# Rescheduling the shared PSUM bank (output projection against max-row transpose), the FFN up/gate and down slots, and moving the FFN input evacuation from the vector to the scalar engine

A Trainium2 kernel in raw Bass, reviewed for correctness before it was run.

## The reference

~~~python
import numpy as np
import jax
import jax.numpy as jnp
def _softmax(x, axis=-1):
    return jax.nn.softmax(x, axis=axis)
def _gelu(x):
    return jax.nn.gelu(x, approximate=True)
def _silu(x):
    return jax.nn.silu(x)
def _sigmoid(x):
    return jax.nn.sigmoid(x)
def _layernorm(x, axis=-1, eps=1e-05):
    m = jnp.mean(x, axis=axis, keepdims=True)
    v = jnp.var(x, axis=axis, keepdims=True)
    return (x - m) / jnp.sqrt(v + eps)
def _scatter_add(tgt, idx, src, axis=0):
    return tgt.at[idx].add(src)
def _segment_sum(src, seg, n):
    return jax.ops.segment_sum(src, seg, n)
kernel_name = 'mk_flamingo_gated_d1_seqx_r4_5eb448'
def setup_inputs(seed: int=0):
    np.random.seed(seed)
    _w = jnp.asarray
    def _rec_inputs():
        import jax
        import jax.numpy as jnp
        _rk = jax.random.key(seed)
        x = -0.0002928 + 1 * jax.random.normal(jax.random.fold_in(_rk, 1), (16, 128, 512), jnp.float32)
        _lenS = 128 - jax.random.randint(jax.random.fold_in(_rk, 7), (16,), 0, max(1, 128 // 4) + 1, jnp.int32)
        _lenS2 = 128 - jax.random.randint(jax.random.fold_in(_rk, 8), (16,), 0, max(1, 128 // 4) + 1, jnp.int32)
        _ctx_2048P = jax.random.normal(jax.random.fold_in(_rk, 11), (16, 16, 512), jnp.float32)
        _ctx_2048c = jax.random.dirichlet(jax.random.fold_in(_rk, 511), 0.3 * jnp.ones((16,), jnp.float32), (16, 128))
        _ctx_2048t = jnp.einsum('bsk,bkd->bsd', _ctx_2048c, _ctx_2048P)
        _ctx_2048t = _ctx_2048t * jax.lax.rsqrt(jnp.mean(jnp.square(_ctx_2048t)) + 1e-12) * 0.953939
        ctx_2048 = -1.39393e-06 + 0.999914 * (_ctx_2048t + 0.3 * jax.random.normal(jax.random.fold_in(_rk, 611), (16, 128, 512), jnp.float32))
        _g = jax.random.normal(jax.random.fold_in(_rk, 9001), (2, 1), jnp.float32)
        _g = jnp.sign(_g) * jnp.maximum(jnp.abs(_g), 1.0) + (_g == 0) * 1.0
        g_xattn = _g[0]
        g_ffn = _g[1]
        return (x, ctx_2048, g_xattn, g_ffn)
    x, ctx_2048, g_xattn, g_ffn = _rec_inputs()
    def _L0_xattn_setup():
        import math
        import jax, jax.numpy as jnp
        import numpy as np
        N_HEADS = 8
        CHANNELS = 128
        K_CH = CHANNELS // N_HEADS
        THETA = 10000.0
        def _rope_freqs(length, dim):
            inv_freq = 1.0 / THETA ** (jnp.arange(0, dim, 2, dtype=jnp.float32) / dim)
            f = jnp.arange(length, dtype=jnp.float32)[:, None] * inv_freq[None, :]
            return jnp.concatenate([f, f], axis=-1)
        def _apply_rotary(pos, t):
            half = t.shape[-1] // 2
            rot = jnp.concatenate([-t[..., half:], t[..., :half]], axis=-1)
            return t * jnp.cos(pos) + rot * jnp.sin(pos)
        def _proj(inp, W, b):
            return jnp.einsum('oc,bct->bot', W, inp) + b[None, :, None]
        key = jax.random.key(seed)
        ks = jax.random.split(key, 10)
        B, C, T = (4, CHANNELS, 512)
        bound = math.sqrt(6.0 / (C + C))
        def w(k):
            return jax.random.uniform(k, (C, C), jnp.float32, -bound, bound)
        return {'x': jax.random.normal(ks[0], (B, C, T), jnp.float32), 'c': jax.random.normal(ks[1], (B, C, T), jnp.float32), 'Wq': w(ks[2]), 'bq': jnp.zeros((C,), jnp.float32), 'Wk': w(ks[3]), 'bk': jnp.zeros((C,), jnp.float32), 'Wv': w(ks[4]), 'bv': jnp.zeros((C,), jnp.float32), 'Wo': w(ks[5]), 'bo': jnp.zeros((C,), jnp.float32)}
    _L0_xattn_all = _L0_xattn_setup()
    _L0_xattn_in = {k: v for k, v in _L0_xattn_all.items() if k in ('Wq', 'bq', 'Wk', 'bk', 'Wv', 'bv', 'Wo', 'bo')}
    del _L0_xattn_all
    def _L0_ffn_setup():
        import jax, jax.numpy as jnp
        import numpy as np
        D_MODEL = 512
        D_EXPERT = 2048
        EPS = 1e-08
        def ternary_quant(w):
            scale = jnp.mean(jnp.abs(w)) + EPS
            q = jnp.clip(jnp.round(w / scale), -1.0, 1.0) * scale
            return w + jax.lax.stop_gradient(q - w)
        key = jax.random.key(seed)
        k_x, k_up, k_gate, k_down = jax.random.split(key, 4)
        std_in = 1.0 / np.sqrt(D_MODEL)
        std_exp = 1.0 / np.sqrt(D_EXPERT)
        return {'x': jax.random.normal(k_x, (4, 512, D_MODEL), dtype=jnp.float32), 'W_up': jax.random.normal(k_up, (D_EXPERT, D_MODEL), dtype=jnp.float32) * std_in, 'W_gate': jax.random.normal(k_gate, (D_EXPERT, D_MODEL), dtype=jnp.float32) * std_in, 'W_down': jax.random.normal(k_down, (D_MODEL, D_EXPERT), dtype=jnp.float32) * std_exp}
    _L0_ffn_all = _L0_ffn_setup()
    _L0_ffn_in = {k: v for k, v in _L0_ffn_all.items() if k in ('W_up', 'W_gate', 'W_down')}
    del _L0_ffn_all
    return {'x': x, 'ctx_2048': ctx_2048, 'g_xattn': g_xattn, 'g_ffn': g_ffn, 'L0_xattn_Wq': _L0_xattn_in['Wq'], 'L0_xattn_bq': _L0_xattn_in['bq'], 'L0_xattn_Wk': _L0_xattn_in['Wk'], 'L0_xattn_bk': _L0_xattn_in['bk'], 'L0_xattn_Wv': _L0_xattn_in['Wv'], 'L0_xattn_bv': _L0_xattn_in['bv'], 'L0_xattn_Wo': _L0_xattn_in['Wo'], 'L0_xattn_bo': _L0_xattn_in['bo'], 'L0_ffn_W_up': _L0_ffn_in['W_up'], 'L0_ffn_W_gate': _L0_ffn_in['W_gate'], 'L0_ffn_W_down': _L0_ffn_in['W_down']}
def reference(x, ctx_2048, g_xattn, g_ffn, L0_xattn_Wq, L0_xattn_bq, L0_xattn_Wk, L0_xattn_bk, L0_xattn_Wv, L0_xattn_bv, L0_xattn_Wo, L0_xattn_bo, L0_ffn_W_up, L0_ffn_W_gate, L0_ffn_W_down):
    import jax
    import jax.numpy as jnp
    def _L0_xattn_ref(x, c, Wq, bq, Wk, bk, Wv, bv, Wo, bo):
        import math
        import jax, jax.numpy as jnp
        import numpy as np
        N_HEADS = 8
        CHANNELS = 128
        K_CH = CHANNELS // N_HEADS
        THETA = 10000.0
        def _rope_freqs(length, dim):
            inv_freq = 1.0 / THETA ** (jnp.arange(0, dim, 2, dtype=jnp.float32) / dim)
            f = jnp.arange(length, dtype=jnp.float32)[:, None] * inv_freq[None, :]
            return jnp.concatenate([f, f], axis=-1)
        def _apply_rotary(pos, t):
            half = t.shape[-1] // 2
            rot = jnp.concatenate([-t[..., half:], t[..., :half]], axis=-1)
            return t * jnp.cos(pos) + rot * jnp.sin(pos)
        def _proj(inp, W, b):
            return jnp.einsum('oc,bct->bot', W, inp) + b[None, :, None]
        b, _, t_t = x.shape
        t_s = c.shape[2]
        q_emb = _rope_freqs(t_t, K_CH)
        k_emb = _rope_freqs(t_s, K_CH)
        def split_heads(t):
            return t.reshape(b, N_HEADS, K_CH, t.shape[2]).transpose(0, 1, 3, 2)
        q = split_heads(_proj(x, Wq, bq))
        k = split_heads(_proj(c, Wk, bk))
        v = split_heads(_proj(c, Wv, bv))
        q = _apply_rotary(q_emb, q)
        k = _apply_rotary(k_emb, k)
        scores = jnp.einsum('bhtc,bhsc->bhts', q, k) / math.sqrt(K_CH)
        p_attn = jax.nn.softmax(scores, axis=-1)
        out = jnp.einsum('bhts,bhsc->bhtc', p_attn, v)
        out = out.transpose(0, 1, 3, 2).reshape(b, N_HEADS * K_CH, t_t)
        return _proj(out, Wo, bo)
    def _L0_ffn_ref(x, W_up, W_gate, W_down):
        import jax, jax.numpy as jnp
        import numpy as np
        D_MODEL = 512
        D_EXPERT = 2048
        EPS = 1e-08
        def ternary_quant(w):
            scale = jnp.mean(jnp.abs(w)) + EPS
            q = jnp.clip(jnp.round(w / scale), -1.0, 1.0) * scale
            return w + jax.lax.stop_gradient(q - w)
        wu = ternary_quant(W_up)
        wg = ternary_quant(W_gate)
        wd = ternary_quant(W_down)
        up = jnp.einsum('bsd,ed->bse', x, wu)
        gate = jnp.einsum('bsd,ed->bse', x, wg)
        hidden = jax.nn.silu(up) * gate
        return jnp.einsum('bse,de->bsd', hidden, wd)
    x = x + jnp.tanh(g_xattn[0]) * _L0_xattn_ref(_layernorm(x, axis=-1), ctx_2048, L0_xattn_Wq, L0_xattn_bq, L0_xattn_Wk, L0_xattn_bk, L0_xattn_Wv, L0_xattn_bv, L0_xattn_Wo, L0_xattn_bo)
    x = x + jnp.tanh(g_ffn[0]) * _L0_ffn_ref(_layernorm(x, axis=-1), L0_ffn_W_up, L0_ffn_W_gate, L0_ffn_W_down)
    return x
_drawn_inputs = setup_inputs
def setup_inputs(seed=0):
    import zlib
    import numpy as np
    out = dict(_drawn_inputs(seed))
    spreads = {'L0_xattn_bq': (0.0, 0.431),
     'L0_xattn_bk': (0.0, 0.8),
     'L0_xattn_bv': (0.0, 0.1),
     'L0_xattn_bo': (0.0, 0.1)}
    factors = {}
    for name, (base, spread) in spreads.items():
        noise = np.random.default_rng([zlib.crc32(name.encode()), seed]).standard_normal(out[name].shape)
        drawn = base * np.exp(spread * noise) if base else spread * noise
        out[name] = jnp.asarray(drawn.astype(out[name].dtype))
    for name, factor in factors.items():
        out[name] = (out[name] * factor).astype(out[name].dtype)
    return out
~~~

## The kernel before

This version passed the check below.

Parts that the change does not touch are left out, as marked.

~~~python
import numpy as np
import concourse.bass as bass
from concourse import mybir
from contextlib import ExitStack
BATCH, CH, SEQ = 16, 128, 512
HEADS = 8
HD = CH // HEADS
EXPERT = 2048
P = 128
TT = SEQ // P
ET = EXPERT // P
GROUP = HEADS // 2
PAIR = 2
PAIRS = BATCH // PAIR
TILES = HEADS * TT
QUADS = TILES // GROUP
QK_SCALE = 16.0
SHIFT = QK_SCALE * QK_SCALE
XN_SCALE = 2048.0
HID_SCALE = 16.0
LAG = 6
SMALL = 5 * CH + 5
MAGIC = 1.5 * 2.0 ** 23
SHIFT_ROW = 96
LN_EPS = 1e-5
TERNARY_EPS = 1e-8
S_OT1, S_OBACK, S_ROW1, S_WO = 4, 7, 8, 9
S_QPROJ, S_KPROJ, S_VPROJ, S_XT0, S_XT1, S_OT0, S_ROW0 = 11, 13, 15, 17, 19, 22, 24
W_ABS_AT = ((-2, 16), (-1, 17), (0, 28))
W_SUM_AT = ((-2, 21), (-1, 21), (1, 1))
W_SCALE_AT = ((-2, 22), (-1, 22), (1, 2))
W_ROUND_AT = ((-2, 24), (-1, 24), (1, 4))
W_QUANT_AT = ((-1, 6), (0, 8), (1, 16))
S_FFN = 20
def flamingo_block(nc, x, ctxt, attn_weights, rotary, wupT, wgateT, wdownT, out):
    f32, f16 = mybir.dt.float32, mybir.dt.float16
    ALU, ACT, AX = mybir.AluOpType, mybir.ActivationFunctionType, mybir.AxisListType
    ctx = ExitStack()
    with ctx:
        def sb(name, shape, dt=f32):
            return ctx.enter_context(nc.sbuf_tensor(name, shape, dt))
        def sem(name):
            return ctx.enter_context(nc.semaphore(name))
        arena = sb("arena", [P, 16384])
        stage_a = arena[:, 0:8192]
        stage_b = arena[:, 8192:16384]
        w_up = sb("w_up", [P, TT, EXPERT], f16)
        w_gate = sb("w_gate", [P, TT, EXPERT], f16)
        w_down = arena[:, 12288:16384].bitcast(f16).rearrange("p (t d) -> p t d", t=ET)
        hid = arena[:, 0:4096].bitcast(f16).rearrange("p (e l r) -> p e l r", e=ET, l=2)
        x1_res = arena[:, 4096:5120].rearrange("p (b t) -> p b t", b=PAIR)
        y_out = arena[:, 5120:6144].rearrange("p (b t) -> p b t", b=PAIR)
        xT = arena[:, 6144:7168].bitcast(f16).rearrange("p (t l r) -> p t l r", t=TT, l=2)
        th = arena[:, 7168:7680].rearrange("p (b r) -> p b r", b=2)
        hu = arena[:, 7680:7936]
# ... lines 56 to 65 left out
        q_hl, k_hl = sb("q_hl", [P, 2, SEQ], f16), sb("k_hl", [P, 2, SEQ], f16)
        v_sb = [sb(f"v_sb{i}", [P, TT, HEADS, 2 * HD]) for i in range(2)]
        o_raw = sb("o_raw", [P, 2, SEQ])
        o_tok = sb("o_tok", [P, TT, CH])
        o_ch = sb("o_ch", [P, SEQ])
        attn = sb("attn", [P, SEQ])
# ... lines 72 to 80 left out
        ones = sb("ones", [P, P])
        maxima = sb("maxima", [P, TILES])
        max16 = sb("max16", [P, TILES], f16)
        max_row = [sb(f"max_row{i}", [16, P], f16) for i in range(2)]
        rec = sb("rec", [P, 2, 16])
# ... lines 86 to 97 left out
        q_scr = nc.dram_tensor("q_scr", [2, P, SEQ], f16, kind="Internal").ap()
        k_scr = nc.dram_tensor("k_scr", [2, P, SEQ], f16, kind="Internal").ap()
        def bank(name):
            return ctx.enter_context(nc.psum_tensor(name, [P, 512], f32))
# ... lines 102 to 113 left out
        abs_done, wsum_ready, wscale_done, winv_done = (sem(n) for n in ("abs_done", "wsum_ready", "wscale_done", "winv_done"))
        rounded, clipped_above, quant_done = sem("rounded"), sem("clipped_above"), sem("quant_done")
        xin_loaded = [sem("xin_loaded0"), sem("xin_loaded1")]
        cin_loaded = [sem("cin_loaded0"), sem("cin_loaded1")]
# ... lines 118 to 125 left out
        st_loaded = [sem("st_loaded0"), sem("st_loaded1")]
        mx_ready, mx_done, max16_done, maxT_ready, max_row_done = (sem(n) for n in ("mx_ready", "mx_done", "max16_done", "maxT_ready", "max_row_done"))
        row_loaded = [sem("row_loaded0"), sem("row_loaded1")]
        st_ready, exp_done, pv_done, o_copied = (sem(n) for n in ("st_ready", "exp_done", "pv_done", "o_copied"))
        oT_ready, rec_done, o_tok_done, ob_ready, o_ch_done = (sem(n) for n in ("oT_ready", "rec_done", "o_tok_done", "ob_ready", "o_ch_done"))
        wo_ready, attn_done, x1_done = sem("wo_ready"), sem("attn_done"), sem("x1_done")
        bn2_done, mv2_done, rstd2_step, xn2_done, xhi_done, xlo_done = (sem(n) for n in ("bn2_done", "mv2_done", "rstd2_step", "xn2_done", "xhi_done", "xlo_done"))
        xT_ready, xT_done = sem("xT_ready"), sem("xT_done")
        ug_ready, tanh_done, hu_done, hb_done, hhi_done, hlo_done = (sem(n) for n in ("ug_ready", "tanh_done", "hu_done", "hb_done", "hhi_done", "hlo_done"))
        x1_moved, y_ready, y_done = sem("x1_moved"), sem("y_ready"), sem("y_done")
        out_written = [sem("out_written0"), sem("out_written1")]
        passed = sem("passed")
        block = ctx.enter_context(nc.Block())
        def wait(eng, s, value, total=None):
            if isinstance(value, int):
                if total is not None:
                    value = min(value, total)
                if value <= 0:
                    return
            eng.wait_ge(s, value)
        def carry_wait(eng):
            eng.sem_inc(passed, 1)
        def exists(b, count=BATCH):
            return not isinstance(b, int) or 0 <= b < count
        def is_at(b, n):
            return isinstance(b, int) and b == n
        def pairs(eng, iteration, last=PAIRS - 2):
            for p in (-1, 0, 1):
                for e in range(PAIR):
                    iteration(p, e)
            with eng.Fori(2, last + 1) as p:
                for e in range(PAIR):
                    iteration(p, e)
            for p in range(last + 1, PAIRS + 2):
                for e in range(PAIR):
                    iteration(p, e)
        def up_gate_span(S):
            n = 6 * (S - S_FFN)
            return range(max(n, 0), max(min(n + 6, 16 * ET), 0))
        def ffn_tile_at(S):
            done = [n // 16 for n in up_gate_span(S) if n % 16 == 15]
            return done[0] if done else None
        @block.tensor
        def _(pe):
            MM, TR = nc.tensor.matmul, nc.tensor.transpose
            def weight_sum(m):
                pe.wait_ge(consts_set, 2)
                pe.wait_ge(abs_done, 4 * (m + 1))
                if m:
                    pe.wait_ge(wscale_done, m)
                MM(ff_ps[0][:, 0:4], ones[:, :], asum[:, m, :], start=True, stop=True).then_inc(wsum_ready, 1)
            def iteration(p, e):
                b = PAIR * p + e
                for s in range(TILES):
                    S = TILES * e + s
                    if exists(b):
                        if s == 0:
                            wait(pe, row_loaded[0], 16 * (b + 1))
                        if s == TILES // 2:
                            wait(pe, row_loaded[1], 16 * (b + 1))
                        h, j = GROUP * (s // 16) + s % 4, (s % 16) // 4
                        wait(pe, exp_done, TILES * b + s - 1)
                        MM(st_ps[s % 2][:, :], k_st[e][0:SHIFT_ROW + 1, h, P * j:P * j + P], q_st[e][0:SHIFT_ROW + 1, h, :],
                           start=True, stop=True).then_inc(st_ready, 1)
                    mb, m = (b, s + TILES - LAG) if s < LAG else (b + 1, s - LAG)
                    me = e if s < LAG else 1 - e
                    if exists(mb):
                        if m == 0 and (is_at(mb, 0) or is_at(mb, 1)):
                            pe.wait_ge(consts_set, 6)
                            pe.wait_ge(rows_zero, 4)
                        if m == 0:
                            wait(pe, st_loaded[me], 128 * (p + 2 if e else p + 1))
                        h, j = m // TT, m % TT
                        wait(pe, mx_done, TILES * mb + m - 1)
                        MM(mx_ps[m % 2][:, :], q_st[me][0:SHIFT_ROW, h, P * j:P * j + P],
                           k_st[me][0:SHIFT_ROW, h, :], start=True, stop=True).then_inc(mx_ready, 1)
                    if exists(p - 1, PAIRS):
                        for n in up_gate_span(S):
                            t, r = n // 16, n % 16
                            if n == 0:
                                wait(pe, xT_done, 2 * p)
                                if is_at(p, 1):
                                    pe.wait_ge(quant_done, 24)
                            if n == 0:
                                wait(pe, y_done, 2 * (p - 1) - 1)
                            if n == 16:
                                wait(pe, y_done, 2 * (p - 1))
                            if r == 0:
                                wait(pe, hb_done, ET * (p - 1) + t - 1)
                            w, c = (w_up, 0) if r < 8 else (w_gate, 256)
                            k, hl = (r % 8) // 2, r % 2
                            mm = MM(ff_ps[t % 2][:, c:c + 256], w[:, k, P * t:P * t + P], xT[:, k, hl, :],
                                    start=(r % 8 == 0), stop=(r % 8 == 7))
                            if r == 15:
                                mm.then_inc(ug_ready, 1)
                    if exists(p - 2, PAIRS) and S < 16:
                        for n in range(4 * S, 4 * S + 4):
                            i, t, hl = n // 32, (n % 32) // 2, n % 2
                            if n % 32 == 0:
                                wait(pe, hb_done, ET * (p - 1))
                            if i == 0 and hl == 0:
                                wait(pe, hlo_done, ET * (p - 2) + t + 1)
                            mm = MM(ff_ps[i][:, :], hid[:, t, hl, P * i:P * i + P], w_down[:, t, :],
                                    start=(n % 32 == 0), stop=(n % 32 == 31))
                        if n % 32 == 31:
                            mm.then_inc(y_ready, 1)
                    qb_, k = (b, (s - 5) // 4) if s >= 5 else (b - 1, QUADS - 1)
                    if s % 4 == 1 and exists(qb_):
                        ve = e if s >= 5 else 1 - e
                        g, j = k // 4, k % 4
                        wait(pe, exp_done, TILES * qb_ + 4 * k + 4)
                        if k == 0:
                            wait(pe, v_done, qb_ + 1)
                            if is_at(qb_, 0):
                                pe.wait_ge(v_ones, 2)
                        if k % 4 == 0:
                            wait(pe, o_copied, 2 * qb_ + g)
                        for a in range(GROUP):
                            mm = MM(pv_ps[32 * a:32 * a + 32, :], v_sb[ve][:, j, GROUP * g + a, :],
                                    probs[:, (4 * k + a) % 8, :], start=(j == 0), stop=(j == TT - 1))
                        mm.then_inc(pv_done, 1)
                    if (s == S_OT1 and exists(b - 1)) or (s == S_OT0 and exists(b)):
                        ob, g = (b - 1, 1) if s == S_OT1 else (b, 0)
                        wait(pe, o_copied, 2 * ob + g + 1)
                        if g:
                            wait(pe, o_tok_done, 2 * ob + g)
                            wait(pe, max_row_done, 2 * (ob + 1) + 1, 2 * BATCH)
                        else:
                            wait(pe, v_done, b + 2, BATCH)
                            wait(pe, attn_done, b)
                            if e == 0:
                                wait(pe, xT_done, 2 * p)
                        for j in range(TT):
                            mm = TR(misc[:, P * j:P * j + P], o_raw[:, g, P * j:P * j + P], ident[:, :])
                        mm.then_inc(oT_ready, 1)
                    if s == S_OBACK and exists(b - 1):
                        wait(pe, o_tok_done, 2 * b)
                        for j in range(TT):
                            mm = TR(misc[:, P * j:P * j + P], o_tok[:, j, :], ident[:, :])
                        mm.then_inc(ob_ready, 1)
                    if (s == S_ROW1 and exists(b)) or (s == S_ROW0 and exists(b + 1)):
                        rb, half = (b, 1) if s == S_ROW1 else (b + 1, 0)
                        wait(pe, max16_done, 2 * rb + half + 1)
                        if half:
                            wait(pe, o_ch_done, b)
                            wait(pe, max_row_done, 2 * b + 1)
                        else:
                            wait(pe, o_tok_done, 2 * b + 1)
                            wait(pe, v_done, b + 2, BATCH)
                        TR(misc16[0:16, 0:P], max16[:, 16 * half:16 * half + 16], ident16[:, :]).then_inc(maxT_ready, 1)
                    if s == S_WO and exists(b - 1):
                        wait(pe, o_ch_done, b)
                        wait(pe, max_row_done, 2 * b + 2, 2 * BATCH)
                        MM(misc[:, :], wo_sb, o_ch[:, :], start=True, stop=True).then_inc(wo_ready, 1)
                    if s == S_QPROJ and exists(b + 2):
                        if is_at(b, -2):
                            pe.wait_ge(small_loaded, 16)
                        wait(pe, xn_done, b + 3)
                        wait(pe, attn_done, b)
                        wait(pe, max_row_done, 2 * b + 2, 2 * BATCH)
                        MM(misc[:, :], wq_sb, xin[e][:, :], start=True, stop=True).then_inc(q_ready, 1)
                    if s == S_KPROJ and exists(b + 2):
                        wait(pe, cin_loaded[e], 16 * (p + 2))
                        wait(pe, qb_done, b + 3)
                        MM(misc[:, :], wk_sb, cin[e][:, :], start=True, stop=True).then_inc(k_ready, 1)
                    if s == S_VPROJ and exists(b + 1):
                        wait(pe, kb_done, b + 3, BATCH)
                        wait(pe, attn_done, b)
                        wait(pe, max_row_done, 2 * b + 2, 2 * BATCH)
                        for j in range(TT):
                            mm = MM(misc[:, P * j:P * j + P], cin[1 - e][:, P * j:P * j + P], wv_sb,
                                    start=True, stop=True)
                        mm.then_inc(v_ready, 1)
                    if e == 0 and s in (S_XT0, S_XT1) and exists(p - 1, PAIRS):
                        i = 0 if s == S_XT0 else 1
                        wait(pe, xlo_done, 2 * (p - 1) + i + 1)
                        wait(pe, v_done, b + 2, BATCH)
                        wait(pe, attn_done, b)
                        if i:
                            wait(pe, xT_done, 2 * (p - 1) + 1)
                        for k in range(TT):
                            for hl in range(2):
                                c = P * (2 * k + hl)
                                mm = TR(misc16[:, c:c + P], x_hl[i][:, hl, P * k:P * k + P], ident16[:, :])
                        mm.then_inc(xT_ready, 1)
                    for m, at in enumerate(W_SUM_AT):
                        if isinstance(b, int) and (b, s) == at:
# ... lines 313 to 315 left out
        def _(act):
            def load_weights(m, src):
                stage = stage_b if m == 1 else stage_a
                for c in range(4):
                    act.dma_start(stage[:, 2048 * c:2048 * c + 2048], src[:, 2048 * c:2048 * c + 2048]).then_inc(w_loaded[m][c], 16)
            act.wait_ge(small_loaded, 16)
            nc.scalar.activation(tgate[:, :], gates, ACT.Tanh).then_inc(gate_tanh, 1)
            act.wait_ge(cin_loaded[0], 16)
            load_weights(0, wupT)
            load_weights(1, wgateT)
            def quarter(m, c):
                stage = stage_b if m == 1 else stage_a
                return stage[:, 2048 * c:2048 * c + 2048]
            def ternary_quarter(m, c):
                if m == 2:
                    return w_down[:, 4 * c:4 * c + 4, :].rearrange("p t d -> p (t d)")
                return (w_up, w_gate)[m][:, c, :]
            def abs_rows(m, c):
                act.wait_ge(w_loaded[m][c], 16)
                if m == 2:
                    act.wait_ge(quant_done, 16)
                nc.scalar.activation(ternary_quarter(m, c), quarter(m, c), ACT.Abs,
                                     accum_out=asum[:, m, c:c + 1]).then_inc(abs_done, 1)
            def round_quarter(m, c):
                act.wait_ge(winv_done, m + 1)
                act.wait_ge(abs_done, 4 * m + c + 1)
                nc.scalar.activation(quarter(m, c), quarter(m, c), ACT.Identity, bias=magic[:, :],
                                     scale=winv[:, m:m + 1]).then_inc(rounded, 1)
            def iteration(p, e):
                b = PAIR * p + e
                for s in range(TILES):
                    S = TILES * e + s
                    if exists(b):
                        wait(act, st_ready, TILES * b + s + 1)
                        if s % 4 == 0:
                            wait(act, pv_done, QUADS * b + s // 4 - 1)
                        nc.scalar.activation(probs[:, s % 8, :], st_ps[s % 2][:, :], ACT.Exp,
                                             scale=1.0 / (SHIFT * float(HD) ** 0.5)).then_inc(exp_done, 1)
                    if (s == 2 and exists(b - 1)) or (s == 18 and exists(b)):
                        ob, g = (b - 1, 1) if s == 2 else (b, 0)
                        wait(act, pv_done, QUADS * ob + 4 * g + 4)
                        wait(act, oT_ready, 2 * (ob - 1) + g + 1)
                        nc.scalar.activation(o_raw[:, g, :], pv_ps[:, :], ACT.Copy).then_inc(o_copied, 1)
                    if s == S_OBACK + 1 and exists(b - 1):
                        wait(act, ob_ready, b)
                        wait(act, wo_ready, b - 1)
                        nc.scalar.activation(o_ch[:, :], misc[:, :], ACT.Copy).then_inc(o_ch_done, 1)
                    if s == S_WO + 1 and exists(b - 1):
                        wait(act, wo_ready, b)
                        wait(act, x1_done, b - 1)
                        nc.scalar.activation(attn[:, :], misc[:, :], ACT.Identity, bias=tbo[:, :],
                                             scale=tgate[:, 0:1]).then_inc(attn_done, 1)
                    if s == S_QPROJ + 1 and exists(b + 2):
                        wait(act, q_ready, b + 3)
                        wait(act, qlo_done, b + 2)
                        if is_at(b, -2):
                            act.wait_ge(dve_small, 1)
                        nc.scalar.activation(qb[:, :], misc[:, :], ACT.Identity, bias=bq16[:, :],
                                             scale=QK_SCALE).then_inc(qb_done, 1)
                    if s == S_KPROJ + 1 and exists(b + 2):
                        wait(act, k_ready, b + 3)
                        wait(act, klo_done, b + 2)
                        nc.scalar.activation(kb[:, :], misc[:, :], ACT.Identity, bias=bk16[:, :],
                                             scale=QK_SCALE).then_inc(kb_done, 1)
                    t = ffn_tile_at(S - 1)
                    if t is not None and exists(p - 1, PAIRS):
                        wait(act, ug_ready, ET * (p - 1) + t + 1)
                        wait(act, hu_done, ET * (p - 1) + t - 1)
                        nc.scalar.activation(th[:, t % 2, :], ff_ps[t % 2][:, 0:256], ACT.Tanh,
                                             scale=up_half[:, :]).then_inc(tanh_done, 1)
                    for m in range(3):
                        for c in range(4):
# ... lines 388 to 391 left out
                            if (b, s - c) == W_ROUND_AT[m]:
                                round_quarter(m, c)
                    if is_at(b, -1) and s == 16:
                        act.wait_ge(quant_done, 8)
                        load_weights(2, wdownT)
            pairs(act, iteration)
        @block.vector
        def _(dve):
            V = nc.vector
# ... lines 401 to 416 left out
            def quantise(m, c):
                src = [stage_a, stage_b, stage_a][m][:, 1024 * c:1024 * c + 1024]
                if m < 2:
                    dst = [w_up, w_gate][m][:, c // 2, 1024 * (c % 2):1024 * (c % 2) + 1024]
                else:
                    dst = w_down[:, 2 * c:2 * c + 2, :].rearrange("p t d -> p (t d)")
                dve.wait_ge(rounded, 4 * m + c // 2 + 1)
                V.tensor_scalar(dst, src, MAGIC + 1.0, MAGIC, ALU.min, ALU.subtract).then_inc(clipped_above, 1)
                dve.wait_ge(clipped_above, 8 * m + c + 1)
                V.tensor_scalar(dst, dst, -1.0, None, ALU.max).then_inc(quant_done, 1)
            def ffn_constants():
                V.tensor_scalar(up_half[:, :], wscale[:, 0:1], 0.5 / XN_SCALE, None, ALU.mult)
# ... lines 429 to 436 left out
            def iteration(p, e):
                b = PAIR * p + e
                for s in range(TILES):
                    S = TILES * e + s
                    mb, m = (b, s + TILES - LAG) if s < LAG else (b + 1, s - LAG)
                    if exists(mb):
                        wait(dve, mx_ready, TILES * mb + m + 1)
                        if m == 0:
                            wait(dve, max16_done, 2 * mb)
                        V.reduce_max(maxima[:, m:m + 1], mx_ps[m % 2][:, :], axis=AX.X).then_inc(mx_done, 1)
                    if (s == LAG - 1 and exists(b)) or (s == LAG + 15 and exists(b + 1)):
                        rb, half = (b, 1) if s == LAG - 1 else (b + 1, 0)
                        wait(dve, mx_done, TILES * rb + 16 * half + 16)
                        wait(dve, maxT_ready, 2 * rb + half - 1)
                        V.tensor_scalar(max16[:, 16 * half:16 * half + 16], maxima[:, 16 * half:16 * half + 16],
                                        1.0 / SHIFT, None, ALU.mult).then_inc(max16_done, 1)
                    if (s == S_ROW1 + 1 and exists(b)) or (s == S_ROW0 + 1 and exists(b + 1)):
                        rb, half = (b, 1) if s == S_ROW1 + 1 else (b + 1, 0)
                        wait(dve, maxT_ready, 2 * rb + half + 1)
                        wait(dve, row_loaded[half], 16 * rb)
                        V.tensor_copy(max_row[half][:, :], misc16[0:16, 0:P]).then_inc(max_row_done, 1)
                    if s == 1 and exists(b + 2):
                        wait(dve, xin_loaded[e], 16 * (p + 2))
# ... lines 460 to 468 left out
                    if (s == S_OT1 + 1 and exists(b - 1)) or (s == S_OT0 + 1 and exists(b)):
                        ob, g = (b - 1, 1) if s == S_OT1 + 1 else (b, 0)
                        wait(dve, oT_ready, 2 * ob + g + 1)
                        wait(dve, o_tok_done, 2 * (ob - 1) + g + 1)
                        V.reciprocal(rec[:, g, :], misc[:, HD::2 * HD]).then_inc(rec_done, 1)
                        wait(dve, rec_done, 2 * ob + g + 1)
                        wait(dve, ob_ready, ob)
                        sums = misc[:, :].rearrange("p (t j c) -> p t j c", t=TT, c=2 * HD)[:, :, :, 0:HD]
                        V.tensor_tensor(o_tok[:, :, 64 * g:64 * g + 64].rearrange("p t (j c) -> p t j c", c=HD), sums,
                                        rec[:, g, :].rearrange("p (t j) -> p t j", t=TT).unsqueeze(3)
                                        .to_broadcast([P, TT, GROUP, HD]), ALU.mult).then_inc(o_tok_done, 1)
                    if s == S_WO + 2 and exists(b - 1):
                        wait(dve, attn_done, b)
                        wait(dve, xres_loaded[1 - e], 16 * (p + 1 if e else p))
                        wait(dve, x1_moved, 16 * (p if e else p - 1), 16 * PAIRS)
                        V.tensor_tensor(x1[:, 1 - e, :], attn[:, :], xres[1 - e][:, :], ALU.add).then_inc(x1_done, 1)
                        wait(dve, x1_done, b)
# ... lines 486 to 489 left out
                        V.bn_aggr(mv2[:, :], stats2[:, :]).then_inc(mv2_done, 1)
                    if s == S_WO + 4 and exists(b - 1):
                        wait(dve, rstd2_step, 3 * b)
                        wait(dve, xlo_done, b - 1)
                        V.tensor_scalar(xn2[:, :], x1[:, 1 - e, :], mv2[:, 0:1], rstd2s[:, :], ALU.subtract,
                                        ALU.mult).then_inc(xn2_done, 1)
                        wait(dve, xn2_done, b)
                        wait(dve, xT_ready, b - 2)
                        V.tensor_copy(x_hl[1 - e][:, 0, :], xn2[:, :]).then_inc(xhi_done, 1)
                    if s == S_QPROJ + 2 and exists(b + 2):
                        wait(dve, qb_done, b + 3)
                        wait(dve, rope_q, 3 * (b + 2))
                        carry_wait(dve)
                        V.stream_shuffle(rq[:, :], qb[:, :], swap).then_inc(rq_done, 1)
                    if s == S_KPROJ + 2 and exists(b + 2):
                        wait(dve, kb_done, b + 3)
                        wait(dve, rope_k, 3 * (b + 2))
                        carry_wait(dve)
                        V.stream_shuffle(rk[:, :], kb[:, :], swap).then_inc(rk_done, 1)
                    if s == S_VPROJ + 1 and exists(b + 1):
                        wait(dve, v_ready, b + 2)
                        wait(dve, pv_done, QUADS * b)
                        V.tensor_tensor(v_sb[1 - e][:, :, :, 0:HD],
                                        misc[:, :].rearrange("p (t h c) -> p t h c", t=TT, c=HD),
                                        bv_sb.rearrange("p (h c) -> p h c", c=HD).unsqueeze(1)
                                        .to_broadcast([P, TT, HEADS, HD]), ALU.add).then_inc(v_done, 1)
                    if s == 18 and exists(b + 2):
                        wait(dve, rope_q, 3 * (b + 3))
                        wait(dve, scr_written, 32 * (b + 2))
                        V.tensor_copy(q_hl[:, 0, :], qb[:, :]).then_inc(qhi_done, 1)
                    if s == 21 and exists(b + 2):
                        wait(dve, rope_k, 3 * (b + 3))
                        V.tensor_copy(k_hl[:, 0, :], kb[:, :]).then_inc(khi_done, 1)
                    if e == 0 and s in (S_XT0 + 1, S_XT1 + 1) and exists(p - 1, PAIRS):
                        i = 0 if s == S_XT0 + 1 else 1
                        wait(dve, xT_ready, 2 * (p - 1) + i + 1)
                        wait(dve, ug_ready, ET * (p - 1))
                        if is_at(p, 1):
                            dve.wait_ge(quant_done, 24)
                        V.tensor_copy(xT[:, :, :, P * i:P * i + P],
                                      misc16.rearrange("p (t l r) -> p t l r", t=TT, l=2)).then_inc(xT_done, 1)
                    t = ffn_tile_at(S - 1)
                    if t is not None and exists(p - 1, PAIRS):
                        n = ET * (p - 1) + t
                        wait(dve, tanh_done, n + 1)
                        wait(dve, hb_done, n)
                        V.scalar_tensor_tensor(out=hu, in0=th[:, t % 2, :], scalar=1.0,
                                               in1=ff_ps[t % 2][:, 0:256], op0=ALU.add, op1=ALU.mult).then_inc(hu_done, 1)
                        wait(dve, hu_done, n + 1)
                        wait(dve, hlo_done, n - 1)
                        V.scalar_tensor_tensor(out=hb[:, t % 2, :], in0=hu, scalar=1.0 / (XN_SCALE * XN_SCALE * HID_SCALE),
                                               in1=ff_ps[t % 2][:, 256:512], op0=ALU.mult, op1=ALU.mult).then_inc(hb_done, 1)
                        wait(dve, hb_done, n + 1)
                        if t == 0:
                            wait(dve, y_ready, 2 * (p - 1))
                        V.tensor_copy(hid[:, t, 0, :], hb[:, t % 2, :]).then_inc(hhi_done, 1)
                    if e == 0 and s in (9, 17) and exists(p - 2, PAIRS):
                        i = 0 if s == 9 else 1
                        wait(dve, y_ready, 2 * (p - 2) + i + 1)
                        wait(dve, x1_moved, 16 * (p - 1))
                        wait(dve, out_written[i], 16 * (p - 1))
                        V.scalar_tensor_tensor(out=y_out[:, i, :], in0=ff_ps[i][:, :], scalar=y_coef[:, :],
                                               in1=x1_res[:, i, :], op0=ALU.mult, op1=ALU.add).then_inc(y_done, 1)
                    for m in range(3):
                        if not isinstance(b, int):
                            continue
                        if (b, s) == W_SCALE_AT[m]:
                            weight_scale(m)
                            if m == 2:
                                ffn_constants()
                        at, first = W_QUANT_AT[m]
                        if b == at and first <= s < first + 8:
                            quantise(m, s - first)
            pairs(dve, iteration)
        @block.gpsimd
        def _(pool):
            G = nc.gpsimd
# ... lines 567 to 580 left out
            def iteration(p, e):
                b = PAIR * p + e
                for s in range(TILES):
                    S = TILES * e + s
                    if s == 1 and exists(b + 2):
# ... lines 586 to 591 left out
                        G.tensor_tensor(rstd1[:, :], ve1[:, :], half_neg[:, :], ALU.pow).then_inc(rstd1_done, 1)
                    if s == S_WO + 3 and exists(b - 1):
                        wait(pool, mv2_done, b)
                        carry_wait(pool)
# ... lines 596 to 624 left out
                    if t is not None and exists(p - 1, PAIRS):
                        wait(pool, hhi_done, ET * (p - 1) + t + 1)
                        G.tensor_tensor(hid[:, t, 1, :], hb[:, t % 2, :], hid[:, t, 0, :],
                                        ALU.subtract).then_inc(hlo_done, 1)
            pairs(pool, iteration)
        @block.sync
        def _(sp):
# ... lines 632 to 650 left out
            def iteration(p, e):
# ... lines 652 to 664 left out
                if exists(b):
                    wait(sp, max_row_done, 2 * b + 2)
                    wait(sp, st_ready, TILES * (b - 1))
                    sp.dma_start(q_st[e][SHIFT_ROW:SHIFT_ROW + 1, GROUP:HEADS, :].rearrange("p h (a t) -> p (h a) t", a=TT),
                                 max_row[1][:, :]).then_inc(row_loaded[1], 16)
# ... lines 670 to 675 left out
                if e == 0 and exists(p - 1, PAIRS):
                    wait(sp, x1_done, 2 * p)
                    wait(sp, y_done, 2 * (p - 1))
                    if is_at(p, 1):
                        sp.wait_ge(quant_done, 24)
                    sp.dma_start(x1_res, x1[:, :, :]).then_inc(x1_moved, 16)
                if exists(b + 1):
                    wait(sp, max_row_done, 2 * (b + 1) + 1)
                    sp.dma_start(q_st[1 - e][SHIFT_ROW:SHIFT_ROW + 1, 0:GROUP, :].rearrange("p h (a t) -> p (h a) t", a=TT),
                                 max_row[0][:, :]).then_inc(row_loaded[0], 16)
                if exists(b + 2):
                    wait(sp, st_loaded[1 - e], 128 * (p + 2 if e else p + 1))
                    wait(sp, qlo_done, b + 3)
                    sp.dma_start(q_scr.rearrange("l p t -> p l t"), q_hl[:, :, :]).then_inc(scr_written, 16)
                    wait(sp, klo_done, b + 3)
                    sp.dma_start(k_scr.rearrange("l p t -> p l t"), k_hl[:, :, :]).then_inc(scr_written, 16)
                    wait(sp, st_ready, TILES * (b + 1))
                    wait(sp, scr_written, 32 * (b + 3))
                    for l in range(2):
# ... lines 695 to 701 left out
            for i in range(PAIR):
                sp.wait_ge(out_written[i], 16 * (PAIRS + 1))
def _tables():
    inv = (np.float32(1.0) / np.float32(10000.0) ** (np.arange(0, HD, 2, dtype=np.float32) / np.float32(HD))).astype(np.float32)
# ... lines 706 to 708 left out
    cos = np.tile(np.cos(f).T, (HEADS, 1)).astype(np.float32)
    sin = np.tile((np.sin(f) * sign[None, :]).T, (HEADS, 1)).astype(np.float32)
    return np.ascontiguousarray(np.stack([cos, sin], axis=1))
def kernel(x, ctx_2048, g_xattn, g_ffn, L0_xattn_Wq, L0_xattn_bq, L0_xattn_Wk, L0_xattn_bk, L0_xattn_Wv,
# ... lines 713 to 731 left out
    for name, v in ins.items():
        v = np.ascontiguousarray(v)
        arrays[f"in_{name}"] = v
        args.append(nc.dram_tensor(f"in_{name}", v.shape, mybir.dt.from_np(v.dtype), kind="ExternalInput").ap())
    out = nc.dram_tensor("out_0", (BATCH, CH, SEQ), mybir.dt.float32, kind="ExternalOutput").ap()
# ... lines 737 to 740 left out
~~~

## The change

The change shortens the attention tail of each batch by running the second output transpose, the back-transpose and the output projection at steps 3, 5 and 7, with the second max-row transpose after them at step 8. The FFN up/gate matmuls are spread evenly over steps 22 to 62 of a pair, and the down projection moves to steps 2 to 17, where each half waits only for the last tile that used its own PSUM bank. The evacuation of the transposed FFN input `xT` moves from the vector engine to the scalar engine to balance load. The semaphore waits on the shared bank `misc` follow the new order.

~~~diff
--- before.py
+++ after.py
@@ -23,16 +23,17 @@
 MAGIC = 1.5 * 2.0 ** 23
 SHIFT_ROW = 96
 LN_EPS = 1e-5
 TERNARY_EPS = 1e-8
-S_OT1, S_OBACK, S_ROW1, S_WO = 4, 7, 8, 9
-S_QPROJ, S_KPROJ, S_VPROJ, S_XT0, S_XT1, S_OT0, S_ROW0 = 11, 13, 15, 17, 19, 22, 24
+S_OT1, S_OBACK, S_WO, S_ROW1 = 3, 5, 7, 8
+S_QPROJ, S_KPROJ, S_VPROJ, S_XT0, S_XT1, S_OT0, S_ROW0 = 11, 13, 15, 17, 19, 22, 25
 W_ABS_AT = ((-2, 16), (-1, 17), (0, 28))
 W_SUM_AT = ((-2, 21), (-1, 21), (1, 1))
 W_SCALE_AT = ((-2, 22), (-1, 22), (1, 2))
 W_ROUND_AT = ((-2, 24), (-1, 24), (1, 4))
 W_QUANT_AT = ((-1, 6), (0, 8), (1, 16))
-S_FFN = 20
+S_DOWN = 2
+S_FFN = 22
 def flamingo_block(nc, x, ctxt, attn_weights, rotary, wupT, wgateT, wdownT, out):
     f32, f16 = mybir.dt.float32, mybir.dt.float16
     ALU, ACT, AX = mybir.AluOpType, mybir.ActivationFunctionType, mybir.AxisListType
     ctx = ExitStack()
@@ -159,10 +160,10 @@
             for p in range(last + 1, PAIRS + 2):
                 for e in range(PAIR):
                     iteration(p, e)
         def up_gate_span(S):
-            n = 6 * (S - S_FFN)
-            return range(max(n, 0), max(min(n + 6, 16 * ET), 0))
+            n = [min(max(16 * ET * k // (2 * TILES - 1 - S_FFN), 0), 16 * ET) for k in (S - S_FFN, S - S_FFN + 1)]
+            return range(*n)
         def ffn_tile_at(S):
             done = [n // 16 for n in up_gate_span(S) if n % 16 == 15]
             return done[0] if done else None
         @block.tensor
@@ -217,13 +218,13 @@
                             mm = MM(ff_ps[t % 2][:, c:c + 256], w[:, k, P * t:P * t + P], xT[:, k, hl, :],
                                     start=(r % 8 == 0), stop=(r % 8 == 7))
                             if r == 15:
                                 mm.then_inc(ug_ready, 1)
-                    if exists(p - 2, PAIRS) and S < 16:
-                        for n in range(4 * S, 4 * S + 4):
+                    if exists(p - 2, PAIRS) and S_DOWN <= S < S_DOWN + 16:
+                        for n in range(4 * (S - S_DOWN), 4 * (S - S_DOWN) + 4):
                             i, t, hl = n // 32, (n % 32) // 2, n % 2
                             if n % 32 == 0:
-                                wait(pe, hb_done, ET * (p - 1))
+                                wait(pe, hb_done, ET * (p - 1) - 1 + i)
                             if i == 0 and hl == 0:
                                 wait(pe, hlo_done, ET * (p - 2) + t + 1)
                             mm = MM(ff_ps[i][:, :], hid[:, t, hl, P * i:P * i + P], w_down[:, t, :],
                                     start=(n % 32 == 0), stop=(n % 32 == 31))
@@ -266,17 +267,16 @@
                     if (s == S_ROW1 and exists(b)) or (s == S_ROW0 and exists(b + 1)):
                         rb, half = (b, 1) if s == S_ROW1 else (b + 1, 0)
                         wait(pe, max16_done, 2 * rb + half + 1)
                         if half:
-                            wait(pe, o_ch_done, b)
+                            wait(pe, attn_done, b)
                             wait(pe, max_row_done, 2 * b + 1)
                         else:
                             wait(pe, o_tok_done, 2 * b + 1)
                             wait(pe, v_done, b + 2, BATCH)
                         TR(misc16[0:16, 0:P], max16[:, 16 * half:16 * half + 16], ident16[:, :]).then_inc(maxT_ready, 1)
                     if s == S_WO and exists(b - 1):
                         wait(pe, o_ch_done, b)
-                        wait(pe, max_row_done, 2 * b + 2, 2 * BATCH)
                         MM(misc[:, :], wo_sb, o_ch[:, :], start=True, stop=True).then_inc(wo_ready, 1)
                     if s == S_QPROJ and exists(b + 2):
                         if is_at(b, -2):
                             pe.wait_ge(small_loaded, 16)
@@ -364,8 +364,17 @@
                         wait(act, wo_ready, b)
                         wait(act, x1_done, b - 1)
                         nc.scalar.activation(attn[:, :], misc[:, :], ACT.Identity, bias=tbo[:, :],
                                              scale=tgate[:, 0:1]).then_inc(attn_done, 1)
+                    if e == 0 and s in (S_XT0 + 1, S_XT1 + 1) and exists(p - 1, PAIRS):
+                        i = 0 if s == S_XT0 + 1 else 1
+                        wait(act, xT_ready, 2 * (p - 1) + i + 1)
+                        wait(act, ug_ready, ET * (p - 1))
+                        if is_at(p, 1):
+                            act.wait_ge(quant_done, 24)
+                        nc.scalar.activation(xT[:, :, :, P * i:P * i + P],
+                                             misc16.rearrange("p (t l r) -> p t l r", t=TT, l=2),
+                                             ACT.Copy).then_inc(xT_done, 1)
                     if s == S_QPROJ + 1 and exists(b + 2):
                         wait(act, q_ready, b + 3)
                         wait(act, qlo_done, b + 2)
                         if is_at(b, -2):
@@ -519,16 +528,8 @@
                         V.tensor_copy(q_hl[:, 0, :], qb[:, :]).then_inc(qhi_done, 1)
                     if s == 21 and exists(b + 2):
                         wait(dve, rope_k, 3 * (b + 3))
                         V.tensor_copy(k_hl[:, 0, :], kb[:, :]).then_inc(khi_done, 1)
-                    if e == 0 and s in (S_XT0 + 1, S_XT1 + 1) and exists(p - 1, PAIRS):
-                        i = 0 if s == S_XT0 + 1 else 1
-                        wait(dve, xT_ready, 2 * (p - 1) + i + 1)
-                        wait(dve, ug_ready, ET * (p - 1))
-                        if is_at(p, 1):
-                            dve.wait_ge(quant_done, 24)
-                        V.tensor_copy(xT[:, :, :, P * i:P * i + P],
-                                      misc16.rearrange("p (t l r) -> p t l r", t=TT, l=2)).then_inc(xT_done, 1)
                     t = ffn_tile_at(S - 1)
                     if t is not None and exists(p - 1, PAIRS):
                         n = ET * (p - 1) + t
                         wait(dve, tanh_done, n + 1)
@@ -542,10 +543,10 @@
                         wait(dve, hb_done, n + 1)
                         if t == 0:
                             wait(dve, y_ready, 2 * (p - 1))
                         V.tensor_copy(hid[:, t, 0, :], hb[:, t % 2, :]).then_inc(hhi_done, 1)
-                    if e == 0 and s in (9, 17) and exists(p - 2, PAIRS):
-                        i = 0 if s == 9 else 1
+                    if e == 0 and s in (S_DOWN + 8, S_DOWN + 16) and exists(p - 2, PAIRS):
+                        i = 0 if s == S_DOWN + 8 else 1
                         wait(dve, y_ready, 2 * (p - 2) + i + 1)
                         wait(dve, x1_moved, 16 * (p - 1))
                         wait(dve, out_written[i], 16 * (p - 1))
                         V.scalar_tensor_tensor(out=y_out[:, i, :], in0=ff_ps[i][:, :], scalar=y_coef[:, :],
~~~

## The check

The check is the build for the chip, then a run in the instruction-level simulator with its race detector on. The run must end, and the outputs must be finite and agree with the reference within bounds. The ways it can end:

A. it passes
B. a data race: two accesses to the same memory (SBUF, PSUM or DRAM) that nothing orders, a PSUM bank conflict among them
C. a semaphore race: a wait that different increments can meet, or an increment or clear that is not ordered with a wait and can change what the wait sees
D. deadlock or hang: instructions wait on each other for ever, whether the build finds the cycle, the simulator stops, or the run times out
E. NaN or inf turns up in an output or on the way
F. wrong values: finite, but they differ from the reference by more than the check allows
G. a read of memory that was never written or still holds another tile's data, or an access out of bounds
H. the build refuses the kernel: no space, an operand or instruction that the hardware rules do not allow, or a check of the builder such as low-precision accumulation
I. the chip stops the program with an error

## The review, before the run

**Bank `misc` / `misc16`.** The order per batch is now OT1 (3), OBACK (5), WO (7), ROW1 (8), Q/K/V (11, 13, 15), XT0/XT1 (17, 19, even batches), OT0 (22), ROW0 (25).
- OT1 waits `max_row_done` 2b+1, which is ROW0's reader, and `o_tok_done` 2b-1. Safe.
- OBACK waits `o_tok_done` 2b, the last read of OT1. Safe.
- WO lost its `max_row_done` wait. The bank's previous reader is now the `o_ch` copy, and `wait(pe, o_ch_done, b)` covers it.
- ROW1 waits `attn_done` b, the reader of WO. At b=0 there is no WO, and `max_row_done` 1 covers ROW0.
- QPROJ and VPROJ both kept `wait(pe, max_row_done, 2 * b + 2, 2 * BATCH)`, so ROW1's reader is covered for b up to 14.
- XT0 follows VPROJ through `v_done`. At b=16 there is no ROW1, and `attn_done` 16 is enough.

**Least trusted place: OT0 at b=15.** No VPROJ exists there, and `attn_done` no longer implies that ROW1 was read. OT0 names only `o_copied`, `v_done` 16 and `attn_done` 15. At s=16, however, PE has waited `row_loaded[1]` 256. SP issued that DMA only after `max_row_done` 32, which the DVE copy of `misc16` increments. The read is therefore ordered before OT0 through SP and the DMA. PE's `hb_done` waits in the same half pair also come from later DVE work.

**`xT` on ScalarE.**
- ACT waits `xT_ready` 2(p-1)+i+1, so the read follows the transposes.
- It waits `ug_ready` 16(p-1), so all matmuls on the old `xT` are finished.
- At p=1 it waits `quant_done` 24, because `xT` lies over `stage_a`.
- All `xT_done` increments now come from ACT. XT1, OT0 and the first up/gate matmul wait for them as before.
- Shapes match at [128, 4, 2, 128], and XT writes all 1024 fp16 columns first. ScalarE may read PSUM at any dtype, and a Copy of fp16 is exact.

**Up/gate span.** The bounds are 256k//41 for k = S-22 and S-21, clamped to 0..256. Consecutive ranges abut. S=22 gives 0..5, S=62 gives 249..255 and S=63 is empty. No range exceeds seven matmuls, so a step ends at most one tile. Tile 15 ends at S=62, as before, so consumers at `S - 1` still see it inside the pair. Tile t+2 starts at least two steps after tile t ends, so the `hb_done` wait can be met.

**Down projection.** There are 64 matmuls at S=2..17, with `y_ready` at S=9 and 17 and DVE reads at s=10 and 18. For i=0 the wait is 16(p-1)-1, which counts through tile 14, the last user of `ff_ps[0]`. For i=1 it is 16(p-1), tile 15 on `ff_ps[1]`. `hid` is still guarded per tile by `hlo_done`. Up/gate reuses the banks after `y_done` 2(p-1)-1 and 2(p-1), both reached before S=22 and S=24 need them.

**Deadlock.**
- PE at s=8 waits for ACT's `attn` at s=8. That needs the s=8 exponential, whose score matmul PE issues earlier in the same step, and WO from s=7.
- DVE at s=9 copies the max row before it waits for `attn_done` and `xres_loaded`, so SP can send row 1 in time for s=16.
- ACT at s=18 needs XT0 from s=17. XT1 at s=19 needs ACT s=18. No cycle.
- SP's `x1_moved` waits for `y_done` at s=18, before row 0 at s=26.
- LN2 moves two steps earlier as a chain (DVE 9, Pool 10, DVE 11) with the same relative order. Its `x_hl` reuse wait `xT_ready` b-2 is unaffected.

**Trips.** On PE, ACT, DVE and Pool, Fori covers p=2..6, where every `exists` holds. The new wait expressions are linear in p. On these engines the tail p=7..9 drains all pairs, with the last down at p=9.

**Numerics.** Same operations and order of accumulation.

A 0.90, B 0.04, C 0.01, D 0.02, E 0.005, F 0.01, G 0.005, H 0.01, I 0.0

Forecast: A

## The result

The version passed the check.

## An earlier try

An earlier version of this change deadlocked:

~~~text
DeadlockException: Deadlock detected!
simulate(): machine quiescent with 30 timeline(s) still parked — deadlock:
  core 0 I-1506: parked on DeviceAcquire { device: Engine { engine: PE, component: WAIT_STAGE }, role: OTHER, parts: DeviceParts { mask: 65535, mode: 0 } }
  core 0 I-1506: parked on SemWait { wait: SyncWait { sync_type: semaphore, id: 187, ant_name: Some("hlo_done"), wait_mode: sem_ge_reg, wait_value: None, wait_reg: Some("PE_tmp_1503") }, receive_overhead_ns: 29 }
  core 0 I-1507: parked on DeviceAcquire { device: Engine { engine: PE, component: WAIT_STAGE }, role: OTHER, parts: DeviceParts { mask: 65535, mode: 0 } }
  core 0 I-1509: parked on DeviceAcquire { device: Engine { engine: PE, component: WAIT_STAGE }, role: OTHER, parts: DeviceParts { mask: 65535, mode: 0 } }
  core 0 I-1510: parked on DeviceAcquire { device: Engine { engine: PE, component: WAIT_STAGE }, role: OTHER, parts: DeviceParts { mask: 65535, mode: 0 } }
  core 0 I-1511: parked on DeviceAcquire { device: Engine { engine: PE, component: WAIT_STAGE }, role: OTHER, parts: DeviceParts { mask: 65535, mode: 0 } }
[cut]
~~~

From that version to this one:

~~~diff
--- before.py
+++ after.py
@@ -155,20 +155,20 @@
                 for e in range(PAIR):
                     iteration(p, e)
             with eng.Fori(2, last + 1) as p:
                 for e in range(PAIR):
                     iteration(p, e)
             for p in range(last + 1, PAIRS + 2):
                 for e in range(PAIR):
                     iteration(p, e)
         def up_gate_span(S):
-            n = 6 * (S - S_FFN)
-            return range(max(n, 0), max(min(n + 6, 16 * ET), 0))
+            n = [min(max(16 * ET * k // (2 * TILES - 1 - S_FFN), 0), 16 * ET) for k in (S - S_FFN, S - S_FFN + 1)]
+            return range(*n)
         def ffn_tile_at(S):
             done = [n // 16 for n in up_gate_span(S) if n % 16 == 15]
             return done[0] if done else None
         @block.tensor
         def _(pe):
             MM, TR = nc.tensor.matmul, nc.tensor.transpose
             def weight_sum(m):
                 pe.wait_ge(consts_set, 2)
                 pe.wait_ge(abs_done, 4 * (m + 1))
~~~

## Which parts matter

Each of these was run through the same check:

- the change without its part at lines 270 to 278 (from `wait(pe, o_ch_done, b)`) of the kernel before: deadlocked ("DeadlockException: Deadlock detected! / simulate(): machine quiescent with 15 timeline(s) still parked — deadlock: /   core 0 I-3830: parked on SemWait { wait: SyncWait { sync_type: semaphore, id: 162, ant_name: Some("st_ready"), wait_mode: sem_ge_imm, wait_value: Some(41), wait_reg: None }, receive_overhead_ns: 4 }")
- the change without its part at lines 368 to 368 (from `if s == S_QPROJ + 1 and exists(b + 2):`) of the kernel before: deadlocked ("DeadlockException: Deadlock detected! / simulate(): machine quiescent with 35 timeline(s) still parked — deadlock: /   core 0 I-3950: parked on SemWait { wait: SyncWait { sync_type: semaphore, id: 162, ant_name: Some("st_ready"), wait_mode: sem_ge_imm, wait_value: Some(85), wait_reg: None }, receive_overhead_ns: 4 }")
- the change without its part at lines 523 to 547 (from `if e == 0 and s in (S_XT0 + 1, S_XT1 + 1) and exists(p - 1, PAIRS):`) of the kernel before: failed with a data race ("PsumBankConflict: PSUM bank conflict (core 0): DVE READ(misc) and the earlier Activation READ(misc) both use PSUM bank 5, partitions 0-31, and nothing orders them: the earlier instruction is Activation instruction #140 and engine DVE is only synchronized with Activation instructions through #136. Two engines may not access one 2048-byte PSUM bank within the same 32-partition quadrant at the same time, reads included and whether or not their bytes overlap (here partitions 0-127 on Activation and 0-127 on DVE): the bank is one single-ported RAM per partiti")

## Why

The review's forecast of A was right. Three areas carried the risk, and the runs shown decide them.

**Order of `WO` and `ROW1` on `misc`.** `WO` is now at s=7 and `ROW1` at s=8. The change removes `wait(pe, max_row_done, 2 * b + 2, 2 * BATCH)` from `WO`, and makes `ROW1` wait `attn_done` b instead of `o_ch_done` b.
- `o_ch_done` covers the previous read of the bank before `WO`. `attn_done` covers the read of `WO` before `ROW1`.
- The run without this part deadlocked. At b=1, s=7, PE waits `max_row_done` 4. The fourth increment is the DVE copy of `ROW1`, whose transpose PE issues at s=8, after the wait.
- PE has issued 32+8 = 40 score matmuls by then, so ACT at s=8 waits `st_ready` 32+8+1 = 41. The message shows 41.
- That run restored both waits together. A version that drops the `WO` wait but keeps `o_ch_done` on `ROW1` was not run. There nothing in `ROW1` itself would order its transpose after ACT's read of `WO`.

**Up/gate span.** Moving `S_FFN` to 22 leaves 42 steps, S=22 to 63.
- At six per step that is 252 of 256 matmuls, since S=63 issues 246..251. That is the earlier try.
- Tile 15 never ends. Neither `ug_ready` nor `ffn_tile_at` sees it, and `hlo_done` stands at 15 after trip p=1.
- In trip p=2 the down projection reaches n=30 (t=15) at S=9 and needs 16. The only later supplier is tile 0 of the same trip, whose matmuls PE reaches from S=22. PE therefore waits for itself.
- The listing shows PE parked on `hlo_done` with a register value. The 16 is counted here, not printed.
- The new bounds `16 * ET * k // (2 * TILES - 1 - S_FFN)` reach 256 at k=41. S=62 issues 249..255, and no step holds more than seven, so at most one tile ends per step.

**Evacuation of `xT` on ACT.** Exactly one engine must do it.
- Without the ACT part, nothing increments `xT_done`. At p=1, e=0 (b=2), PE at s=19 waits `xT_done` 1 for `S_XT1`. It has issued 84 score matmuls, so ACT at s=20 waits `st_ready` 85, the value printed.
- Without the part at lines 523 to 547, the DVE copy stays beside the ACT one. Both wait for `xT_ready`, `ug_ready` and, at p=1, `quant_done`; neither waits for the other. The simulator reports two unordered reads of `misc`. The Trainium skill's PSUM page says reads against reads also collide in one bank and quadrant.
- That run also kept the old drain steps 9 and 17. Those read `ff_ps`, so the duplicated copy is the likely pair. The message does not name a step.

**Places no separate run tests.**
- OT0 at b=15 has no VPROJ before it. The order comes from `wait(pe, row_loaded[1], 16 * (b + 1))` at s=16. SP issues that DMA after `max_row_done` 32.
- The down wait `ET * (p - 1) - 1 + i` counts tile 14 for `ff_ps[0]` and tile 15 for `ff_ps[1]`. The second is already implied, because the i=0 half waits `hlo_done` for t=15. The second value therefore adds no order; a smaller first value was not run.

The passing run shows that these orders satisfy this check. It does not show that each wait is needed, or that the new schedule is faster.

## On a chip

The pass says nothing about speed: whether moving the `xT` copy to ScalarE and spreading the up/gate matmuls gains time is shown nowhere. That ScalarE may read fp16 from PSUM, and that two engines which access one bank and quadrant at the same time raise an error and can get wrong data instead of stalling, rests on the Trainium skill's PSUM page; no chip run of this kernel is shown.

## The review in hindsight

The review was right, and two steps decided it. One was "WO lost its `max_row_done` wait. The bank's previous reader is now the `o_ch` copy", with ROW1 put on `attn_done`; the run without that part deadlocks on exactly this order. The other was working out the span to its end, "S=62 gives 249..255 and S=63 is empty"; the earlier try failed because its last four matmuls had no step.

It also noted that "All `xT_done` increments now come from ACT", which fits the two failing runs with that move half applied. Its doubt about OT0 at b=15 was closed by a line of code, the `row_loaded[1]` wait, and the pass agrees. No real flaw appears. It did not remark that the i=1 down wait is already implied by `hlo_done` for t=15, which changes nothing.

## What to carry to other kernels

When two users of a shared PSUM bank swap places, redo both waits: a wait left in the user that now comes first, for the one that the same in-order engine now issues second, makes that engine wait for itself. When a work span starts later in a fixed number of steps, multiply steps by rate and compare with the total; four matmuls without a step held back one tile's increments and stopped the next trip. When an evacuation moves to another engine, check that exactly one copy remains: with none its semaphore starves, and the run here with two failed on an unordered pair of reads of the bank.
